# A change to a kernel

A Trainium2 kernel in Tile. Each change is traced through the code before it is run; then its result is given, and at the end why.

## The inputs

The reference program's inputs, by name, type and shape:

~~~text
L0_attn_x: float32 [8, 1024, 256]
L0_attn_Wq: float32 [16, 256, 64]
L0_attn_Wk: float32 [16, 256, 64]
L0_attn_Wv: float32 [16, 256, 64]
L0_attn_Wp: float32 [1024, 256]
L0_attn_bp: float32 [256]
L0_attn_rel_table: float32 [33, 16]
L0_ffn_W_r: float32 [256, 256]
L0_ffn_W_k: float32 [256, 256]
L0_ffn_W_v: float32 [256, 256]
L0_ffn_mu_r: float32 [256]
L0_ffn_mu_k: float32 [256]
~~~

## The kernel

This version passes the check below. Parts that the changes do not touch are left out, as marked.

~~~python
from contextlib import ExitStack
import concourse.bass as bass
import concourse.tile as tile
from concourse import mybir
from concourse.masks import make_identity
from concourse._compat import with_exitstack
F32 = mybir.dt.float32
AF = mybir.ActivationFunctionType
ALU = mybir.AluOpType
AX = mybir.AxisListType
PSUM = bass.MemoryType.PSUM
EPS = 1e-5
MAX_REL = 16
MASKED = -1e30
STEPS = ((7, 1), (6, 0), (5, 3), (4, 2))
HOP = 0.25
LANDING = 2.5
SWITCH = 0.2
ISSUE = 0.66
RECORD = {512: 0.24, 384: 0.195, 256: 0.145, 128: 0.092}
class Buf:
    def __init__(self, ring, name):
        self.ring, self.name = ring, name
        self.maker, self.tile, self.writers, self.users = None, None, [], []
        self.old = ring.owners[-ring.n] if len(ring.owners) >= ring.n else None
        self.before = ring.owners[-1] if ring.owners else None
        ring.owners.append(self)
class Ring:
    def __init__(self, pool, shape, tag, n):
        self.pool, self.shape, self.tag, self.n, self.owners = pool, shape, tag, n, []
    def __call__(self, name):
        return Buf(self, name)
class Task:
    def __init__(self, eng, cost, fn, prio, mode, banks):
        self.eng, self.cost, self.fn, self.prio, self.mode = eng, cost, fn, prio, mode
        self.banks, self.held, self.readers = banks, [], [0] * banks
        self.deps, self.makes, self.frees = [], [], []
        self.users, self.left, self.ready, self.end = [], 0, 0.0, None
class Planner:
    def __init__(self, banks, between):
        self.between = between
        self.tasks = []
        self.ready = {e: [] for e in ("pe", "sp", "act", "dve", "pool")}
        self.free = dict.fromkeys(self.ready, 0.0)
        self.mode, self.gate = None, None
        self.bank_free = dict.fromkeys(range(banks), 0.0)
    def add(self, eng, cost, fn, *deps, w=(), r=(), prio=0.0, mode="full", banks=0, frees=None):
        t = Task(eng, cost, fn, prio, mode, banks)
        t.deps = list(deps)
        if self.gate is not None:
            t.deps.append(self.gate)
        for b in r:
            b, part = b if isinstance(b, tuple) else (b, None)
            t.deps += [d for p, d in b.writers if part is None or p == part]
            b.users.append(t)
        for b in w:
            b, part = b if isinstance(b, tuple) else (b, None)
            if b.maker is None:
                b.maker = t
                t.makes.append(b)
                if b.old is not None:
                    t.deps.append(b.old.users)
                if b.before is not None:
                    t.deps.append(b.before.maker)
            elif b.maker is not t:
                t.deps.append(b.maker)
            if frees is not None and b.old is not None:
                frees[0].deps.append(b.old.users)
            if frees is not None and b.maker is not t and (frees[0], 0) not in b.maker.frees:
                frees[0].deps.append(b.maker)
            b.writers.append((part, t))
            b.users.append(t)
        if frees is not None:
            t.deps.append(frees[0])
            t.frees.append(frees)
            frees[0].readers[frees[1]] += 1
        self.tasks.append(t)
        return t
# ... lines 79 to 100 left out
    def run(self):
        new, self.tasks = self.tasks, []
        for t in new:
            deps = set()
            for d in t.deps:
                deps.update(d if isinstance(d, list) else [d])
            for d in deps - {t}:
                if d.end is None:
                    d.users.append(t)
                    t.left += 1
                else:
                    t.ready = max(t.ready, self.seen(d, t))
        for t in new:
            if not t.left:
                self.ready[t.eng].append(t)
        for _ in new:
            picks = list(filter(None, map(self.pick, self.ready)))
            if not picks:
                self.between(min(self.bank_free, key=self.bank_free.get))
                self.mode = "full"
                picks = list(filter(None, map(self.pick, self.ready)))
            start, t = min(picks, key=lambda g: g[0])
            self.ready[t.eng].remove(t)
            if t.eng == "pe":
                start += SWITCH * self.switch(t)
                self.mode = t.mode
            t.held = sorted(self.bank_free, key=self.bank_free.get)[: t.banks]
            for i in t.held:
                del self.bank_free[i]
            for b in t.makes:
                b.tile = b.ring.pool.tile(
                    b.ring.shape, F32, tag=b.ring.tag, name=b.name, bufs=b.ring.n
                )
            t.fn()
            t.end = self.free[t.eng] = start + t.cost
            for d, i in t.frees:
                d.readers[i] -= 1
                if not d.readers[i]:
                    self.bank_free[d.held[i]] = t.end + HOP
            for u in t.users:
                u.ready = max(u.ready, self.seen(t, u))
                u.left -= 1
                if not u.left:
                    self.ready[u.eng].append(u)
# ... lines 145 to 161 left out
):
    nc = tc.nc
    B, T, C = x.shape
    H, _, D = Wq.shape
    P = 128
    NT = T // P
    NC = C // P
    NPAIR = H // 2
    NCP = NT // 2
    CT = 2 * P
    HB = 512
    BW = P + MAX_REL
    WL = P - 1 + BW
    QD = 32
    NQ = P // QD
    QSCALE = D**-0.5
    NS = len(STEPS)
    assert (NT, NC) == (8, 2)
    const = ctx.enter_context(tc.tile_pool(name="const", bufs=1))
    ctx.enter_context(tc.manual_schedule())
    ident = const.tile([P, P], F32, name="ident")
    make_identity(nc, ident)
    wp_sb = const.tile([P, NPAIR, C], F32, name="wp_sb")
    wrT = const.tile([P, NC, C], F32, name="wrT")
    wkT = const.tile([P, NC, C], F32, name="wkT")
    wvT = const.tile([P, NC, C], F32, name="wvT")
    bp_bc = const.tile([P, C], F32, name="bp_bc")
    mu = const.tile([P, 2, NC], F32, name="mu")
    onem = const.tile([P, 2, NC], F32, name="onem")
    bm = const.tile([P, H, BW], F32, name="bm")
    mhalf = const.tile([P, 2], F32, name="mhalf")
    nc.gpsimd.memset(mhalf, -0.5)
    dram = ctx.enter_context(tc.tile_pool(name="dram", bufs=1, space=bass.MemoryType.DRAM))
    ps_l = ctx.enter_context(tc.tile_pool(name="ps_l", bufs=1, space=PSUM))
    ps_m = ctx.enter_context(tc.tile_pool(name="ps_m", bufs=1, space=PSUM))
    small = ctx.enter_context(tc.tile_pool(name="small", bufs=4))
    ins = ctx.enter_context(tc.tile_pool(name="ins", bufs=1))
    acts = ctx.enter_context(tc.tile_pool(name="acts", bufs=1))
    bank = [ps_m.tile([P, HB], F32, name=f"pm{i}") for i in range(4)]
# ... lines 201 to 204 left out
    add = plan.add
    def pm(t, i=0):
        return bank[t.held[i]]
    def halves(t, i=0):
        return pm(t, i).rearrange("p (k f) -> p k f", k=2)
    rows2 = [P, 2, C]
    R = {
        "xin": Ring(ins, rows2, "xin", 1),
        "xre": Ring(ins, rows2, "xre", 1),
        "wq": Ring(ins, [P, NC, P], "wq", 1),
        "wk": Ring(ins, [P, NC, P], "wk", 1),
        "wv": Ring(ins, [P, 2, NC, D], "wv", 1),
        "xn": Ring(acts, rows2, "xn", 1),
        "yn": Ring(acts, rows2, "yn", 1),
        "ao": Ring(acts, rows2, "ao", 1),
        "f": Ring(acts, rows2, "f", 1),
        "xkr": Ring(acts, [P, NC, CT], "xkr", 1),
        "xr": Ring(acts, [P, NC, CT], "xr", 1),
        "ynT": Ring(acts, [P, NC, CT + 1], "ynT", 1),
        "q": Ring(acts, [P, T], "q", 2),
        "k": Ring(acts, [P, T], "k", 2),
        "v": Ring(acts, [P, NT, P], "v", 2),
        "sl": Ring(ps_l, [P, 2, T], "sl", 1),
        "pl": Ring(acts, [P, T], "pl", 3),
        "ph": Ring(acts, [P, HB], "ph", 4),
        "carry": Ring(small, [P, NC], "carry", 2),
    }
    for n in ("ve", "nm", "rs", "nb"):
        R[n] = Ring(small, [P, 2], n, 4)
    for n in ("nmax", "rcp"):
        R[n] = Ring(small, [P, 2], n, 6)
    R["tot"] = Ring(small, [P, 2], "tot", 6)
    for c in range(NCP):
        R["oT", c] = Ring(acts, [P, CT], f"oT{c}", NPAIR)
        R["y", c] = Ring(acts, rows2, f"y{c}", 1)
    for g in range(2):
        R["xnT", g] = Ring(acts, [P, NC, HB], f"xnT{g}", 2)
    def rows_of(t, b, c):
        return t[b, c * CT : (c + 1) * CT, :].rearrange("(n p) c -> p n c", p=P)
    def load_rows(buf, b, c, prio):
        add(
            "sp",
            ISSUE,
            lambda: nc.sync.dma_start(buf.tile, rows_of(x, b, c)),
            w=[buf],
            prio=prio,
        )
    weights = {}
    def load_wqk(u, prio):
        pr = units[u][1]
        for name, w in (("q", Wq), ("k", Wk)):
            buf = weights[u, name] = R["w" + name](f"w{name}_{u}")
            def go(buf=buf, w=w):
                for cc in range(NC):
                    nc.sync.dma_start(
                        buf.tile[:, cc, :].rearrange("p (h d) -> p h d", d=D),
                        w[2 * pr : 2 * pr + 2, cc * P : (cc + 1) * P, :].rearrange(
                            "h p d -> p h d"
                        ),
                    )
            add("sp", 2 * ISSUE, go, w=[buf], prio=prio)
    def load_wv(u, prio):
        pr = units[u][1]
        buf = weights[u, "v"] = R["wv"](f"wv_{u}")
        def go():
            nc.sync.dma_start(
                buf.tile.rearrange("p h c d -> p (h c) d"),
                Wv[2 * pr : 2 * pr + 2].rearrange("h (c p) d -> p (h c) d", p=P),
            )
        add("sp", ISSUE, go, w=[buf], prio=prio)
    def norm_stats(src, what, prio):
        ve, nm = R["ve"](f"ve_{what}"), R["nm"](f"nm_{what}")
        def go():
            st = small.tile([P, 2, 6], F32, tag="st", name=f"st_{what}")
            mv = small.tile([P, 2, 2], F32, tag="mv", name=f"mv_{what}")
            for i in range(2):
                nc.vector.bn_stats(st[:, i, :], src.tile[:, i, :])
            for i in range(2):
                nc.vector.bn_aggr(mv[:, i, :], st[:, i, :])
            nc.vector.tensor_scalar(ve.tile, mv[:, :, 1], EPS, None, ALU.add)
            nc.vector.tensor_scalar(nm.tile, mv[:, :, 0], -1.0, None, ALU.mult)
        add("dve", 1.4, go, r=[src], w=[ve, nm], prio=prio + 0.5)
        return ve, nm
    def normed(dst, src, rn, what, prio):
        ve, nm = rn
        rs, nb = R["rs"](f"rs_{what}"), R["nb"](f"nb_{what}")
        def power():
            nc.gpsimd.tensor_tensor(rs.tile, ve.tile, mhalf, ALU.pow)
            nc.gpsimd.tensor_tensor(nb.tile, nm.tile, rs.tile, ALU.mult)
        add("pool", 1.0, power, r=[ve, nm], w=[rs, nb], prio=prio + 0.3)
        def go():
            for i in range(2):
                nc.gpsimd.tensor_scalar(
                    dst.tile[:, i, :],
                    src.tile[:, i, :],
                    rs.tile[:, i : i + 1],
                    nb.tile[:, i : i + 1],
                    ALU.mult,
                    ALU.add,
                )
        return add("pool", 1.1, go, r=[src, rs, nb], w=[dst], prio=prio + 0.3)
    def plus(dst, other, prio):
        def go():
            nc.gpsimd.tensor_tensor(dst.tile, dst.tile, other.tile, ALU.add)
        add("pool", 1.3, go, r=[dst, other], w=[dst], prio=prio + 0.3)
    def turned(dst, view, src, prio, part=None):
        def go():
            for k in range(2):
                for cc in range(NC):
                    nc.tensor.transpose(
                        halves(t)[:, cc, k * P : (k + 1) * P],
                        src.tile[:, k, cc * P : (cc + 1) * P],
                        ident,
                    )
# ... lines 319 to 326 left out
        )
    def stages_in(b, c, first=False):
        box = {}
        def s0(prio):
            box["x"] = (R["y", c] if first else R["xin"])(f"xin_{b}_{c}")
            load_rows(box["x"], b, c, prio)
        def s1(prio):
            box["rn"] = norm_stats(box["x"], f"in_{b}_{c}", prio)
        def s2(prio):
            box["xn"] = R["xn"](f"xn_{b}_{c}")
            normed(box["xn"], box["x"], box["rn"], f"in_{b}_{c}", prio)
        def s3(prio):
            g, i = divmod(c, 2)
            if i == 0:
                xnT[b, g] = R["xnT", g](f"xnT_{b}_{g}")
            turned(xnT[b, g], lambda t: t[:, :, i * CT : (i + 1) * CT], box["xn"], prio)
        return [s0, s1, s2, s3]
    def stages_out(b, c):
        box = {}
        def mm(k, prio):
            def go():
                for pr in range(NPAIR):
                    nc.tensor.matmul(
                        pm(t)[:, :C],
                        oT[b, pr, c].tile[:, k * P : (k + 1) * P],
                        wp_sb[:, pr, :],
                        start=(pr == 0),
                        stop=(pr == NPAIR - 1),
                    )
            t = add(
                "pe",
                3.6,
                go,
                wp_done,
                r=[oT[b, pr, c] for pr in range(NPAIR)],
                prio=prio + 0.5,
                banks=1,
            )
            add(
                "dve",
                0.35,
                lambda: nc.vector.tensor_tensor(
                    box["ao"].tile[:, k, :], pm(t)[:, :C], bp_bc, ALU.add
                ),
                w=[box["ao"]],
                frees=(t, 0),
                prio=prio - 0.3,
            )
        def s0(prio):
            box["ao"] = R["ao"](f"ao_{b}_{c}")
            mm(0, prio)
        def s1(prio):
            mm(1, prio)
            box["rn"] = norm_stats(box["ao"], f"ao_{b}_{c}", prio)
            box["x"] = R["xre"](f"xre_{b}_{c}")
            load_rows(box["x"], b, c, prio)
        def s2(prio):
            ys[b, c] = R["y", c](f"y_{b}_{c}")
            normed(ys[b, c], box["ao"], box["rn"], f"ao_{b}_{c}", prio)
            plus(ys[b, c], box["x"], prio)
        return [s0, s1, s2]
    def stages_ffn(b, c):
        box = {}
        def s0(prio):
            box["rn"] = norm_stats(ys[b, c], f"y_{b}_{c}", prio)
        def s1(prio):
            box["yn"] = R["yn"](f"yn_{b}_{c}")
            normed(box["yn"], ys[b, c], box["rn"], f"y_{b}_{c}", prio)
        def s2(prio):
            ynT = box["ynT"] = R["ynT"](f"ynT_{b}_{c}")
            if c == 0:
# ... lines 398 to 409 left out
            if c + 1 < NCP:
                new = carry[b, c] = R["carry"](f"carry_{b}_{c}")
                add(
                    "pool",
                    0.15,
                    lambda: nc.gpsimd.tensor_copy(new.tile, ynT.tile[:, :, CT]),
                    r=[ynT],
                    w=[new],
                    prio=prio,
                )
        def s3(prio):
            for w, name, tag in ((1, "xk", "xkr"), (0, "xr", "xr")):
                buf = box[name] = R[tag](f"{name}_{b}_{c}")
                def go(w=w, buf=buf):
                    for cc in range(NC):
                        nc.scalar.mul(
                            buf.tile[:, cc, :],
                            box["ynT"].tile[:, cc, 0:CT],
                            onem[:, w, cc : cc + 1],
                        )
                add("act", 0.6, go, r=[box["ynT"]], w=[buf], prio=prio + 0.5)
        def s4(prio):
            for w, name in ((1, "xk"), (0, "xr")):
                buf = box[name]
                def go(w=w, buf=buf):
                    for cc in range(NC):
                        nc.vector.scalar_tensor_tensor(
                            buf.tile[:, cc, :],
                            box["ynT"].tile[:, cc, 1 : CT + 1],
                            mu[:, w, cc : cc + 1],
                            buf.tile[:, cc, :],
                            ALU.mult,
                            ALU.add,
                        )
                add("dve", 0.8, go, r=[box["ynT"], buf], w=[buf], prio=prio + 0.5)
        def s5(prio):
            def go():
                for kk in range(NC):
                    for cc in range(NC):
                        nc.tensor.matmul(
                            halves(t)[:, kk, :],
                            wkT[:, cc, kk * P : (kk + 1) * P],
                            box["xk"].tile[:, cc, :],
                            start=(cc == 0),
                            stop=(cc == NC - 1),
                        )
            t = add("pe", 1.85, go, r=[box["xk"]], prio=prio + 0.5, banks=1)
            ka = box["ka"] = R["ynT"](f"ka_{b}_{c}")
            add(
                "act",
                0.5,
                lambda: nc.scalar.activation(ka.tile[:, :, :CT], halves(t), AF.Relu),
                w=[ka],
                frees=(t, 0),
# ... lines 464 to 475 left out
        def second(lhs, w, prio):
            def go():
                for kk in range(2):
                    for cc in range(NC):
                        nc.tensor.matmul(
                            halves(t)[:, kk, :],
                            lhs.tile[:, cc, kk * P : (kk + 1) * P],
                            w[:, cc, :],
                            start=(cc == 0),
                            stop=(cc == NC - 1),
                        )
            t = add("pe", 1.85, go, r=[lhs], prio=prio + 0.5, banks=1)
            return t
        def s6(prio):
            t = second(box["xr"], wrT, prio)
            r = box["r"] = R["xkr"](f"r_{b}_{c}")
            add(
                "act",
                0.5,
                lambda: nc.scalar.activation(r.tile, halves(t), AF.Tanh, scale=0.5),
                w=[r],
                frees=(t, 0),
                prio=prio - 0.2,
            )
        def s7(prio):
            t = second(box["ka"], wvT, prio)
            f = box["f"] = R["f"](f"f_{b}_{c}")
            add(
                "dve",
                0.65,
                lambda: nc.vector.scalar_tensor_tensor(
                    f.tile, box["r"].tile, 1.0, halves(t), ALU.add, ALU.mult
                ),
                r=[box["r"]],
                w=[f],
                frees=(t, 0),
                prio=prio - 0.3,
            )
# ... lines 514 to 527 left out
    NU = len(units)
    xnT, oT, ys, carry = {}, {}, {}, {}
    qkv, dd, blk = {}, {}, {}
    def do_qk(u, name, g, prio):
        if u >= NU:
            return
        b = units[u][0]
        if (u, name) not in qkv:
            qkv[u, name] = R[name](f"{name}_{u}")
        w, src, dst = weights[u, name], xnT[b, g], qkv[u, name]
        def go():
            for cc in range(NC):
                nc.tensor.matmul(
                    pm(t),
                    w.tile[:, cc, :],
                    src.tile[:, cc, :],
                    start=(cc == 0),
                    stop=(cc == NC - 1),
                )
        t = add("pe", 1.72, go, r=[w, src], prio=prio, banks=1)
        add(
            "act",
            0.5,
            lambda: nc.scalar.mul(
                dst.tile[:, g * HB : (g + 1) * HB], pm(t), QSCALE if name == "q" else 1.0
            ),
            w=[(dst, g)],
            frees=(t, 0),
            prio=prio - 0.5,
        )
    def do_v(u, g, prio):
        if u >= NU:
            return
        b = units[u][0]
        if (u, "v") not in qkv:
            qkv[u, "v"] = R["v"](f"v_{u}")
        w, src, dst = weights[u, "v"], xnT[b, g], qkv[u, "v"]
        n = NT // 2
        def view():
            return pm(t).rearrange("p (k f) -> p k f", f=P)
        def go():
            for k in range(n):
                for cc in range(NC):
                    nc.tensor.matmul(
                        view()[:, k, :],
                        src.tile[:, cc, k * P : (k + 1) * P],
                        w.tile[:, :, cc, :],
                        start=(cc == 0),
                        stop=(cc == NC - 1),
                    )
        t = add("pe", 1.9, go, r=[w, src], prio=prio, banks=1)
        add(
            "act",
            0.5,
            lambda: nc.scalar.copy(dst.tile[:, g * n : (g + 1) * n, :], view()),
            w=[(dst, g)],
            frees=(t, 0),
            prio=prio - 0.5,
        )
    def do_scores(u, tb, prio):
        n = (tb + 1) * P
        big = n > HB
        pr = units[u][1]
# ... lines 591 to 593 left out
        def s(hh):
            return sl.tile[:, hh, :] if big else pm(t, hh)
        def go():
            for c0 in range(0, n, HB):
                c1 = min(n, c0 + HB)
                for hh in range(2):
                    rows = slice(hh * D, (hh + 1) * D)
                    nc.tensor.matmul(
                        s(hh)[:, c0:c1],
                        q.tile[rows, tb * P : (tb + 1) * P],
                        k.tile[rows, c0:c1],
                        start=True,
                        stop=True,
                    )
# ... lines 608 to 628 left out
        for hh in range(2):
# ... lines 630 to 666 left out
        for hh in range(2):
# ... lines 668 to 671 left out
            p = z["p"][hh]
            add("pool", 0.2 + n / 1160, scale, r=[p, rcp], w=[p], prio=prio)
        return z
    def turn_long(z, prio):
        tb, n, u = z["tb"], z["n"], z["u"]
        k = tb // 2
        state = blk.setdefault(k, {"turns": [], "move": []})
        for hh in range(2):
            p = z["p"][hh]
            def go(hh=hh, p=p):
                nc.vector.transpose(
                    blocks[k][:, : tb + 1, :, tb % 2, hh, :].rearrange("p a r j -> p (a r) j"),
                    p.tile[:, :n].rearrange("p (a j) -> p a j", j=QD),
                )
            state["turns"].append(
                add("dve", 0.1 + n / 960, go, *state["move"], r=[p], prio=prio)
            )
        if tb % 2 == 0:
            d = dd[u, k] = Rd["dl"](f"d_{u}_{k}")
            def move():
                for r in range(NQ):
                    for q in range(NQ):
                        nc.sync.dma_start(
                            d.tile[r * QD : (r + 1) * QD, : 2 * k + 2, q, :, :, :].rearrange(
                                "p a t h j -> p a (t h j)"
                            ),
                            blocks[k][q * QD : (q + 1) * QD, :, r, :, :, :].rearrange(
                                "p a t h j -> p a (t h j)"
                            ),
                        )
            m = add("sp", 16 * ISSUE, move, *state["turns"], w=[d], prio=prio)
            blk[k] = {"turns": [], "move": [m]}
    def turn_short(z, prio):
        tb, u, ps = z["tb"], z["u"], z["p"]
        k, m = tb // 2, tb + 1
        if tb % 2:
            dd[u, k] = Rd[f"dh{k}"](f"d_{u}_{k}")
        d = dd[u, k]
        def turn(heads):
            def view():
                return pm(t).rearrange("p (a j) -> p a j", j=P)
            def go():
                for i, hh in enumerate(heads):
                    for j in range(m):
                        nc.tensor.transpose(
                            view()[:, i * m + j, :], ps[hh].tile[:, j * P : (j + 1) * P], ident
                        )
            def place():
                if len(heads) == 2:
                    dst = d.tile[:, :m, tb % 2, :, :]
                    src = view()[:, : 2 * m, :].rearrange("p (h a) j -> p a h j", h=2)
                else:
                    dst, src = d.tile[:, :m, tb % 2, heads[0], :], view()[:, :m, :]
                nc.scalar.copy(dst, src)
            t = add(
                "pe",
                0.11 * m * len(heads),
                go,
                r=[ps[hh] for hh in heads],
                prio=prio + 0.2,
                mode="turn",
                banks=1,
            )
            add(
                "act",
                0.07 + len(heads) * m * P * 0.00081,
                place,
                w=[d],
                frees=(t, 0),
                prio=prio - 0.2,
            )
        for heads in [(0, 1)] if 2 * m * P <= HB else [(0,), (1,)]:
            turn(heads)
    def do_av(couples, prio):
        def go():
            for i, (u, k) in enumerate(couples):
                d, v, acc = dd[u, k].tile, qkv[u, "v"].tile, pm(t, i)
                long = 2 * k + 2 > NT // 2
                for jt in range(2 * k + 2):
                    for hh in range(2):
                        rows = slice(hh * D, (hh + 1) * D)
                        if not long:
                            t0 = 0 if jt <= 2 * k else 1
                            dst = acc[rows, t0 * P : CT].rearrange("p (t j) -> p t j", j=P)
                            src = d[:, jt, t0:2, hh, :]
                        elif jt <= 2 * k:
                            dst = acc[rows, :CT].rearrange("p (g j) -> p g j", j=QD)
                            src = d[:, jt, :, :, hh, :].rearrange("p q t j -> p (q t) j")
                        else:
                            dst = acc[rows, :CT].rearrange("p (q t j) -> p q t j", t=2, j=QD)
                            dst = dst[:, :, 1, :]
                            src = d[:, jt, :, 1, hh, :]
                        nc.tensor.matmul(
                            dst,
                            v[:, jt, rows],
                            src,
                            start=(jt == 0),
                            stop=(jt == 2 * k + 1),
                        )
        t = add(
            "pe",
            sum((2 * k + 1) * 0.445 + 0.26 for _, k in couples),
            go,
            r=[dd[c] for c in couples]
            + [(qkv[u, "v"], g) for u, k in couples for g in range(k // 2 + 1)],
            prio=prio + 0.1,
            mode="cols",
            banks=len(couples),
        )
        def save(i, u, k):
            b, pr = units[u]
            o = oT[b, pr, k] = R["oT", k](f"oT_{u}_{k}")
            def go():
                src = pm(t, i)[:, :CT]
                if 2 * k + 2 > NT // 2:
                    nc.scalar.copy(
                        o.tile.rearrange("p (t q j) -> p t q j", t=2, j=QD),
                        src.rearrange("p (q t j) -> p t q j", t=2, j=QD),
                    )
                else:
                    nc.scalar.copy(o.tile, src)
            add("act", 0.3, go, w=[o], frees=(t, i), prio=prio - 0.2)
        for i, (u, k) in enumerate(couples):
            save(i, u, k)
    def start_lists(lists, prio, lag):
        n = max(len(s) + i * lag for i, s in enumerate(lists))
        for j in range(n):
            for i, s in enumerate(lists):
                if 0 <= j - i * lag < len(s):
                    s[j - i * lag](prio)
    soft = {}
    with tc.tile_pool(name="prep", bufs=1) as prep:
        tab = prep.tile([P, MAX_REL + 1, H], F32, name="tab")
# ... lines 805 to 809 left out
        for src in (W_r, W_k, W_v):
            raw = prep.tile([P, NC, C], F32, tag="raw", name="raw", bufs=3)
# ... lines 812 to 816 left out
        line = prep.tile([P, H, WL], F32, name="line")
        nc.gpsimd.memset(line[:, :, 0:P], 0.0)
        nc.gpsimd.memset(line[:, :, P + MAX_REL : WL], MASKED)
        skew = dram.tile([P, H * WL], F32, name="skew")
# ... lines 821 to 863 left out
        for half in range(2):
# ... lines 865 to 871 left out
        )
        def turn_weights(raw, dst, scale):
            def go():
                for cc in range(NC):
                    for kk in range(NC):
                        nc.tensor.transpose(
                            halves(t)[:, cc, kk * P : (kk + 1) * P],
                            raw[:, kk, cc * P : (cc + 1) * P],
                            ident,
                        )
            t = add("pe", 0.44, go, soft[0, 1]["scores"], mode="turn", banks=1)
            add("act", 0.5, lambda: nc.scalar.mul(dst, halves(t), scale), frees=(t, 0), prio=-0.5)
        for raw, dst, scale in zip(raws, (wrT, wkT, wvT), (1.0, 1.0, 0.5)):
            turn_weights(raw, dst, scale)
        plan.run()
    turnp = ctx.enter_context(tc.tile_pool(name="turnp", bufs=1))
    blocks = {}
    for k in (2, 3):
        blocks[k] = turnp.tile([P, 2 * k + 2, NQ, 2, 2, QD], F32, name=f"blocks{k}")
        nc.vector.memset(blocks[k][:, 2 * k + 1, :, 0, :, :], 0.0)
    Rd = {
        "dl": Ring(turnp, [P, NT, NQ, 2, 2, QD], "dl", 1),
        "dh0": Ring(turnp, [P, 2, 2, 2, P], "dh0", 1),
        "dh1": Ring(turnp, [P, 4, 2, 2, P], "dh1", 1),
    }
    LAST = NU * NS
    ahead = {}
    def later(step, stages):
        for i, s in enumerate(stages):
            ahead.setdefault(step + i, []).append(s)
    for b in range(B):
        end = (b + 1) * NPAIR * NS
        if b + 1 < B:
            for i, c in enumerate((0, 3, 1, 2)):
                later(end + 2 * i, stages_out(b, c))
            for c in range(NCP):
                later(end + 3 + 6 * c, stages_ffn(b, c))
                later(end - NPAIR * NS + 6 + 4 * c, stages_in(b + 1, c))
    for m in range(LAST):
        u, st = divmod(m, NS)
        if m + 1 < LAST:
            nu, nst = divmod(m + 1, NS)
            for half in range(2):
                soft[m + 1, half] = do_scores(nu, STEPS[nst][half], m)
        if st == 1 and u > 0:
            do_av([(u - 1, 2), (u - 1, 1)], m)
        if st == 3:
            do_av([(u, 3), (u, 0)], m)
            if u + 2 < NU:
                load_wqk(u + 2, m)
            if u + 1 < NU:
                load_wv(u + 1, m)
        if m + 1 < LAST:
            plan.gate = soft[m + 1, 0]["scores"]
        for s in ahead.pop(m, []):
            s(m)
        plan.gate = None
        turn_long(soft.pop((m, 0)), m)
        turn_short(soft.pop((m, 1)), m)
        if st == 0:
            do_v(u, 0, m + 0.3)
            do_qk(u + 1, "k", 0, m + 0.4)
            do_qk(u + 1, "k", 1, m + 0.6)
        elif st == 1:
            do_qk(u + 1, "q", 1, m + 0.4)
        elif st == 2:
            do_qk(u + 1, "q", 0, m + 0.4)
            do_v(u, 1, m + 0.3)
    b = B - 1
    do_av([(NU - 1, 2), (NU - 1, 1)], LAST)
    start_lists([stages_out(b, c) for c in (0, 3, 1, 2)], LAST, 2)
    start_lists([stages_ffn(b, c) for c in range(NCP)], LAST, 3)
    plan.run()
_INS = [
    "L0_attn_x",
# ... lines 947 to 958 left out
_OUTS = [((8, 1024, 256), "float32")]
def kernel(**inputs):
# ... lines 961 to 967 left out
    for name in _INS:
        a = _np.ascontiguousarray(inputs[name])
        arrays[f"in_{name}_dram"] = a
        args.append(nc.dram_tensor(f"in_{name}_dram", a.shape, _mybir.dt.from_np(a.dtype), kind="ExternalInput").ap())
    for i, (shape, dtype) in enumerate(_OUTS):
        dt = _mybir.dt.from_np(_np.dtype(dtype))
        args.append(nc.dram_tensor(f"out_{i}_dram", shape, dt, kind="ExternalOutput").ap())
# ... lines 975 to 980 left out
~~~

## The check

Each version is built for the chip and then run in the instruction-level simulator with its race detector on. The run must end, and the outputs must be finite and agree with the reference within bounds. A version can fail by a data race, a semaphore race, a deadlock, NaN or inf, wrong values, a read of memory that it has not written, or a refusal by the build. The simulator fills memory that was never written with NaN and refuses most reads of bytes that still belong to an earlier tile. Tile gives a tile its slot at its first write; tiles of one tag take their slots in the order in which the code first writes them, while other ready work may be reordered; a deadlock over slots is found when the kernel is built.

## Change 1, to the kernel above

~~~diff
--- before.py
+++ after.py
@@ -13,14 +13,15 @@
 MAX_REL = 16
 MASKED = -1e30
 STEPS = ((7, 1), (6, 0), (5, 3), (4, 2))
+GROUPS = ({3: 0, 0: 8}, {2: 0, 1: 6})
 HOP = 0.25
 LANDING = 2.5
 SWITCH = 0.2
 ISSUE = 0.66
 RECORD = {512: 0.24, 384: 0.195, 256: 0.145, 128: 0.092}
 class Buf:
-    def __init__(self, ring, name):
-        self.ring, self.name = ring, name
+    def __init__(self, ring, name, view):
+        self.ring, self.name, self.view = ring, name, view
         self.maker, self.tile, self.writers, self.users = None, None, [], []
         self.old = ring.owners[-ring.n] if len(ring.owners) >= ring.n else None
         self.before = ring.owners[-1] if ring.owners else None
@@ -28,8 +29,8 @@
 class Ring:
     def __init__(self, pool, shape, tag, n):
         self.pool, self.shape, self.tag, self.n, self.owners = pool, shape, tag, n, []
-    def __call__(self, name):
-        return Buf(self, name)
+    def __call__(self, name, view=None):
+        return Buf(self, name, view)
 class Task:
     def __init__(self, eng, cost, fn, prio, mode, banks):
         self.eng, self.cost, self.fn, self.prio, self.mode = eng, cost, fn, prio, mode
@@ -131,6 +132,8 @@
                 b.tile = b.ring.pool.tile(
                     b.ring.shape, F32, tag=b.ring.tag, name=b.name, bufs=b.ring.n
                 )
+                if b.view is not None:
+                    b.tile = b.view(b.tile)
             t.fn()
             t.end = self.free[t.eng] = start + t.cost
             for d, i in t.frees:
@@ -167,7 +170,9 @@
     NT = T // P
     NC = C // P
     NPAIR = H // 2
+    HP = NPAIR // 2
     NCP = NT // 2
+    NA = NT + 2
     CT = 2 * P
     HB = 512
     BW = P + MAX_REL
@@ -216,26 +221,25 @@
         "wv": Ring(ins, [P, 2, NC, D], "wv", 1),
         "xn": Ring(acts, rows2, "xn", 1),
         "yn": Ring(acts, rows2, "yn", 1),
-        "ao": Ring(acts, rows2, "ao", 1),
-        "f": Ring(acts, rows2, "f", 1),
         "xkr": Ring(acts, [P, NC, CT], "xkr", 1),
         "xr": Ring(acts, [P, NC, CT], "xr", 1),
         "ynT": Ring(acts, [P, NC, CT + 1], "ynT", 1),
         "q": Ring(acts, [P, T], "q", 2),
         "k": Ring(acts, [P, T], "k", 2),
-        "v": Ring(acts, [P, NT, P], "v", 2),
+        "v": Ring(acts, [P, NT, P], "v", 1),
         "sl": Ring(ps_l, [P, 2, T], "sl", 1),
         "pl": Ring(acts, [P, T], "pl", 3),
         "ph": Ring(acts, [P, HB], "ph", 4),
         "carry": Ring(small, [P, NC], "carry", 2),
     }
     for n in ("ve", "nm", "rs", "nb"):
-        R[n] = Ring(small, [P, 2], n, 4)
+        for what in ("in", "ao", "y", "f"):
+            R[n, what] = Ring(small, [P, 2], f"{n}_{what}", 2)
     for n in ("nmax", "rcp"):
         R[n] = Ring(small, [P, 2], n, 6)
     R["tot"] = Ring(small, [P, 2], "tot", 6)
     for c in range(NCP):
-        R["oT", c] = Ring(acts, [P, CT], f"oT{c}", NPAIR)
+        R["oT", c] = Ring(acts, [P, CT], f"oT{c}", HP + 1)
         R["y", c] = Ring(acts, rows2, f"y{c}", 1)
     for g in range(2):
         R["xnT", g] = Ring(acts, [P, NC, HB], f"xnT{g}", 2)
@@ -273,7 +277,7 @@
             )
         add("sp", ISSUE, go, w=[buf], prio=prio)
     def norm_stats(src, what, prio):
-        ve, nm = R["ve"](f"ve_{what}"), R["nm"](f"nm_{what}")
+        ve, nm = (R[n, what.split("_")[0]](f"{n}_{what}") for n in ("ve", "nm"))
         def go():
             st = small.tile([P, 2, 6], F32, tag="st", name=f"st_{what}")
             mv = small.tile([P, 2, 2], F32, tag="mv", name=f"mv_{what}")
@@ -287,7 +291,7 @@
         return ve, nm
     def normed(dst, src, rn, what, prio):
         ve, nm = rn
-        rs, nb = R["rs"](f"rs_{what}"), R["nb"](f"nb_{what}")
+        rs, nb = (R[n, what.split("_")[0]](f"{n}_{what}") for n in ("rs", "nb"))
         def power():
             nc.gpsimd.tensor_tensor(rs.tile, ve.tile, mhalf, ALU.pow)
             nc.gpsimd.tensor_tensor(nb.tile, nm.tile, rs.tile, ALU.mult)
@@ -341,52 +345,61 @@
                 xnT[b, g] = R["xnT", g](f"xnT_{b}_{g}")
             turned(xnT[b, g], lambda t: t[:, :, i * CT : (i + 1) * CT], box["xn"], prio)
         return [s0, s1, s2, s3]
-    def stages_out(b, c):
-        box = {}
-        def mm(k, prio):
+    def project_out(b, c, part, prio):
+        prs = range(part * HP, (part + 1) * HP)
+        if part == 0:
+            ys[b, c] = R["y", c](f"y_{b}_{c}")
+        y = ys[b, c]
+        def one(k):
             def go():
-                for pr in range(NPAIR):
+                for pr in prs:
                     nc.tensor.matmul(
                         pm(t)[:, :C],
                         oT[b, pr, c].tile[:, k * P : (k + 1) * P],
                         wp_sb[:, pr, :],
-                        start=(pr == 0),
-                        stop=(pr == NPAIR - 1),
+                        start=(pr == prs[0]),
+                        stop=(pr == prs[-1]),
                     )
             t = add(
                 "pe",
-                3.6,
+                1.85,
                 go,
                 wp_done,
-                r=[oT[b, pr, c] for pr in range(NPAIR)],
+                r=[oT[b, pr, c] for pr in prs],
                 prio=prio + 0.5,
                 banks=1,
             )
+            def plus_old():
+                dst = y.tile[:, k, :]
+                nc.vector.tensor_tensor(dst, pm(t)[:, :C], bp_bc if part == 0 else dst, ALU.add)
             add(
                 "dve",
                 0.35,
-                lambda: nc.vector.tensor_tensor(
-                    box["ao"].tile[:, k, :], pm(t)[:, :C], bp_bc, ALU.add
-                ),
-                w=[box["ao"]],
+                plus_old,
+                r=[] if part == 0 else [y],
+                w=[y],
                 frees=(t, 0),
                 prio=prio - 0.3,
             )
+        for k in range(2):
+            one(k)
+    def stages_out(b, c):
         def s0(prio):
-            box["ao"] = R["ao"](f"ao_{b}_{c}")
-            mm(0, prio)
-        def s1(prio):
-            mm(1, prio)
-            box["rn"] = norm_stats(box["ao"], f"ao_{b}_{c}", prio)
-            box["x"] = R["xre"](f"xre_{b}_{c}")
-            load_rows(box["x"], b, c, prio)
-        def s2(prio):
-            ys[b, c] = R["y", c](f"y_{b}_{c}")
-            normed(ys[b, c], box["ao"], box["rn"], f"ao_{b}_{c}", prio)
-            plus(ys[b, c], box["x"], prio)
-        return [s0, s1, s2]
+            project_out(b, c, 1, prio)
+            rn = norm_stats(ys[b, c], f"ao_{b}_{c}", prio)
+            xre = R["xre"](f"xre_{b}_{c}")
+            load_rows(xre, b, c, prio)
+            normed(ys[b, c], ys[b, c], rn, f"ao_{b}_{c}", prio + 1)
+            plus(ys[b, c], xre, prio + 1)
+        return [s0]
     def stages_ffn(b, c):
         box = {}
+        def buf(name, tag, spare):
+            if b < B - 1:
+                return R[tag](f"{name}_{b}_{c}")
+            return R[spare](
+                f"{name}_{b}_{c}", lambda t: t[:, : NC * CT].rearrange("p (k f) -> p k f", k=NC)
+            )
         def s0(prio):
             box["rn"] = norm_stats(ys[b, c], f"y_{b}_{c}", prio)
         def s1(prio):
@@ -418,30 +431,30 @@
                     prio=prio,
                 )
         def s3(prio):
-            for w, name, tag in ((1, "xk", "xkr"), (0, "xr", "xr")):
-                buf = box[name] = R[tag](f"{name}_{b}_{c}")
-                def go(w=w, buf=buf):
+            for w, name, tag, spare in ((1, "xk", "xkr", "pl"), (0, "xr", "xr", "ph")):
+                dst = box[name] = buf(name, tag, spare)
+                def go(w=w, dst=dst):
                     for cc in range(NC):
                         nc.scalar.mul(
-                            buf.tile[:, cc, :],
+                            dst.tile[:, cc, :],
                             box["ynT"].tile[:, cc, 0:CT],
                             onem[:, w, cc : cc + 1],
                         )
-                add("act", 0.6, go, r=[box["ynT"]], w=[buf], prio=prio + 0.5)
+                add("act", 0.6, go, r=[box["ynT"]], w=[dst], prio=prio + 0.5)
         def s4(prio):
             for w, name in ((1, "xk"), (0, "xr")):
-                buf = box[name]
-                def go(w=w, buf=buf):
+                dst = box[name]
+                def go(w=w, dst=dst):
                     for cc in range(NC):
                         nc.vector.scalar_tensor_tensor(
-                            buf.tile[:, cc, :],
+                            dst.tile[:, cc, :],
                             box["ynT"].tile[:, cc, 1 : CT + 1],
                             mu[:, w, cc : cc + 1],
-                            buf.tile[:, cc, :],
+                            dst.tile[:, cc, :],
                             ALU.mult,
                             ALU.add,
                         )
-                add("dve", 0.8, go, r=[box["ynT"], buf], w=[buf], prio=prio + 0.5)
+                add("dve", 0.8, go, r=[box["ynT"], dst], w=[dst], prio=prio + 0.5)
         def s5(prio):
             def go():
                 for kk in range(NC):
@@ -454,7 +467,7 @@
                             stop=(cc == NC - 1),
                         )
             t = add("pe", 1.85, go, r=[box["xk"]], prio=prio + 0.5, banks=1)
-            ka = box["ka"] = R["ynT"](f"ka_{b}_{c}")
+            ka = box["ka"] = buf("ka", "ynT", "k")
             add(
                 "act",
                 0.5,
@@ -488,7 +501,7 @@
             return t
         def s6(prio):
             t = second(box["xr"], wrT, prio)
-            r = box["r"] = R["xkr"](f"r_{b}_{c}")
+            r = box["r"] = buf("r", "xkr", "q")
             add(
                 "act",
                 0.5,
@@ -499,14 +512,14 @@
             )
         def s7(prio):
             t = second(box["ka"], wvT, prio)
-            f = box["f"] = R["f"](f"f_{b}_{c}")
+            f = box["f"] = box["r"]
             add(
                 "dve",
                 0.65,
                 lambda: nc.vector.scalar_tensor_tensor(
-                    f.tile, box["r"].tile, 1.0, halves(t), ALU.add, ALU.mult
+                    f.tile, f.tile, 1.0, halves(t), ALU.add, ALU.mult
                 ),
-                r=[box["r"]],
+                r=[f],
                 w=[f],
                 frees=(t, 0),
                 prio=prio - 0.3,
@@ -672,95 +685,56 @@
             p = z["p"][hh]
             add("pool", 0.2 + n / 1160, scale, r=[p, rcp], w=[p], prio=prio)
         return z
-    def turn_long(z, prio):
+    def turn(z, prio):
         tb, n, u = z["tb"], z["n"], z["u"]
         k = tb // 2
-        state = blk.setdefault(k, {"turns": [], "move": []})
-        for hh in range(2):
-            p = z["p"][hh]
-            def go(hh=hh, p=p):
+        g = 0 if k in GROUPS[0] else 1
+        a0 = GROUPS[g][k]
+        state = blk.setdefault(g, {"turns": [], "move": []})
+        def one(hh, p):
+            def go():
                 nc.vector.transpose(
-                    blocks[k][:, : tb + 1, :, tb % 2, hh, :].rearrange("p a r j -> p (a r) j"),
+                    blocks[g][:, a0 : a0 + tb + 1, :, tb % 2, hh, :].rearrange(
+                        "p a r j -> p (a r) j"
+                    ),
                     p.tile[:, :n].rearrange("p (a j) -> p a j", j=QD),
                 )
             state["turns"].append(
                 add("dve", 0.1 + n / 960, go, *state["move"], r=[p], prio=prio)
             )
-        if tb % 2 == 0:
-            d = dd[u, k] = Rd["dl"](f"d_{u}_{k}")
-            def move():
-                for r in range(NQ):
-                    for q in range(NQ):
-                        nc.sync.dma_start(
-                            d.tile[r * QD : (r + 1) * QD, : 2 * k + 2, q, :, :, :].rearrange(
-                                "p a t h j -> p a (t h j)"
-                            ),
-                            blocks[k][q * QD : (q + 1) * QD, :, r, :, :, :].rearrange(
-                                "p a t h j -> p a (t h j)"
-                            ),
-                        )
-            m = add("sp", 16 * ISSUE, move, *state["turns"], w=[d], prio=prio)
-            blk[k] = {"turns": [], "move": [m]}
-    def turn_short(z, prio):
-        tb, u, ps = z["tb"], z["u"], z["p"]
-        k, m = tb // 2, tb + 1
-        if tb % 2:
-            dd[u, k] = Rd[f"dh{k}"](f"d_{u}_{k}")
-        d = dd[u, k]
-        def turn(heads):
-            def view():
-                return pm(t).rearrange("p (a j) -> p a j", j=P)
-            def go():
-                for i, hh in enumerate(heads):
-                    for j in range(m):
-                        nc.tensor.transpose(
-                            view()[:, i * m + j, :], ps[hh].tile[:, j * P : (j + 1) * P], ident
-                        )
-            def place():
-                if len(heads) == 2:
-                    dst = d.tile[:, :m, tb % 2, :, :]
-                    src = view()[:, : 2 * m, :].rearrange("p (h a) j -> p a h j", h=2)
-                else:
-                    dst, src = d.tile[:, :m, tb % 2, heads[0], :], view()[:, :m, :]
-                nc.scalar.copy(dst, src)
-            t = add(
-                "pe",
-                0.11 * m * len(heads),
-                go,
-                r=[ps[hh] for hh in heads],
-                prio=prio + 0.2,
-                mode="turn",
-                banks=1,
-            )
-            add(
-                "act",
-                0.07 + len(heads) * m * P * 0.00081,
-                place,
-                w=[d],
-                frees=(t, 0),
-                prio=prio - 0.2,
-            )
-        for heads in [(0, 1)] if 2 * m * P <= HB else [(0,), (1,)]:
-            turn(heads)
-    def do_av(couples, prio):
+        for hh in range(2):
+            one(hh, z["p"][hh])
+    def shuffle(u, g, prio):
+        d = dd[u, g] = R["d"](f"d_{u}_{g}")
+        def move():
+            for r in range(NQ):
+                for q in range(NQ):
+                    nc.sync.dma_start(
+                        d.tile[r * QD : (r + 1) * QD, :, q, :, :, :].rearrange(
+                            "p a t h j -> p a (t h j)"
+                        ),
+                        blocks[g][q * QD : (q + 1) * QD, :, r, :, :, :].rearrange(
+                            "p a t h j -> p a (t h j)"
+                        ),
+                    )
+        m = add("sp", 16 * ISSUE, move, *blk[g]["turns"], w=[d], prio=prio)
+        blk[g] = {"turns": [], "move": [m]}
+    def do_av(u, g, prio):
+        if not 0 <= u < NU:
+            return
         def go():
-            for i, (u, k) in enumerate(couples):
-                d, v, acc = dd[u, k].tile, qkv[u, "v"].tile, pm(t, i)
-                long = 2 * k + 2 > NT // 2
+            for i, (k, a0) in enumerate(GROUPS[g].items()):
+                d, v, acc = dd[u, g].tile, qkv[u, "v"].tile, pm(t, i)
                 for jt in range(2 * k + 2):
                     for hh in range(2):
                         rows = slice(hh * D, (hh + 1) * D)
-                        if not long:
-                            t0 = 0 if jt <= 2 * k else 1
-                            dst = acc[rows, t0 * P : CT].rearrange("p (t j) -> p t j", j=P)
-                            src = d[:, jt, t0:2, hh, :]
-                        elif jt <= 2 * k:
+                        if jt <= 2 * k:
                             dst = acc[rows, :CT].rearrange("p (g j) -> p g j", j=QD)
-                            src = d[:, jt, :, :, hh, :].rearrange("p q t j -> p (q t) j")
+                            src = d[:, a0 + jt, :, :, hh, :].rearrange("p q t j -> p (q t) j")
                         else:
                             dst = acc[rows, :CT].rearrange("p (q t j) -> p q t j", t=2, j=QD)
                             dst = dst[:, :, 1, :]
-                            src = d[:, jt, :, 1, hh, :]
+                            src = d[:, a0 + jt, :, 1, hh, :]
                         nc.tensor.matmul(
                             dst,
                             v[:, jt, rows],
@@ -770,29 +744,29 @@
                         )
         t = add(
             "pe",
-            sum((2 * k + 1) * 0.445 + 0.26 for _, k in couples),
+            sum((2 * k + 1) * 0.445 + 0.26 for k in GROUPS[g]),
             go,
-            r=[dd[c] for c in couples]
-            + [(qkv[u, "v"], g) for u, k in couples for g in range(k // 2 + 1)],
+            r=[dd[u, g]] + [(qkv[u, "v"], h) for h in range(2)],
             prio=prio + 0.1,
             mode="cols",
-            banks=len(couples),
-        )
-        def save(i, u, k):
+            banks=2,
+        )
+        def save(i, k):
             b, pr = units[u]
             o = oT[b, pr, k] = R["oT", k](f"oT_{u}_{k}")
-            def go():
-                src = pm(t, i)[:, :CT]
-                if 2 * k + 2 > NT // 2:
-                    nc.scalar.copy(
-                        o.tile.rearrange("p (t q j) -> p t q j", t=2, j=QD),
-                        src.rearrange("p (q t j) -> p t q j", t=2, j=QD),
-                    )
-                else:
-                    nc.scalar.copy(o.tile, src)
-            add("act", 0.3, go, w=[o], frees=(t, i), prio=prio - 0.2)
-        for i, (u, k) in enumerate(couples):
-            save(i, u, k)
+            add(
+                "act",
+                0.3,
+                lambda: nc.scalar.copy(
+                    o.tile.rearrange("p (t q j) -> p t q j", t=2, j=QD),
+                    pm(t, i)[:, :CT].rearrange("p (q t j) -> p t q j", t=2, j=QD),
+                ),
+                w=[o],
+                frees=(t, i),
+                prio=prio - 0.2,
+            )
+        for i, k in enumerate(GROUPS[g]):
+            save(i, k)
     def start_lists(lists, prio, lag):
         n = max(len(s) + i * lag for i, s in enumerate(lists))
         for j in range(n):
@@ -885,15 +859,12 @@
             turn_weights(raw, dst, scale)
         plan.run()
     turnp = ctx.enter_context(tc.tile_pool(name="turnp", bufs=1))
-    blocks = {}
-    for k in (2, 3):
-        blocks[k] = turnp.tile([P, 2 * k + 2, NQ, 2, 2, QD], F32, name=f"blocks{k}")
-        nc.vector.memset(blocks[k][:, 2 * k + 1, :, 0, :, :], 0.0)
-    Rd = {
-        "dl": Ring(turnp, [P, NT, NQ, 2, 2, QD], "dl", 1),
-        "dh0": Ring(turnp, [P, 2, 2, 2, P], "dh0", 1),
-        "dh1": Ring(turnp, [P, 4, 2, 2, P], "dh1", 1),
-    }
+    blocks = []
+    for g in range(2):
+        blocks.append(turnp.tile([P, NA, NQ, 2, 2, QD], F32, name=f"blocks{g}"))
+        for k, a0 in GROUPS[g].items():
+            nc.vector.memset(blocks[g][:, a0 + 2 * k + 1, :, 0, :, :], 0.0)
+    R["d"] = Ring(turnp, [P, NA, NQ, 2, 2, QD], "d", 2)
     LAST = NU * NS
     ahead = {}
     def later(step, stages):
@@ -901,24 +872,31 @@
             ahead.setdefault(step + i, []).append(s)
     for b in range(B):
         end = (b + 1) * NPAIR * NS
+        mid = end - HP * NS
+        for i, c in enumerate((0, 3, 1, 2)):
+            later(mid + 3 + i, [lambda prio, b=b, c=c: project_out(b, c, 0, prio)])
         if b + 1 < B:
             for i, c in enumerate((0, 3, 1, 2)):
-                later(end + 2 * i, stages_out(b, c))
+                later(end + 1 + 2 * i, stages_out(b, c))
             for c in range(NCP):
-                later(end + 3 + 6 * c, stages_ffn(b, c))
-                later(end - NPAIR * NS + 6 + 4 * c, stages_in(b + 1, c))
+                ffn = stages_ffn(b, c)
+                later(end + 6 + 3 * c, [lambda prio, ffn=ffn: start_lists([ffn], prio, 1)])
+                later(end - 15 + 2 * c, stages_in(b + 1, c))
     for m in range(LAST):
         u, st = divmod(m, NS)
         if m + 1 < LAST:
             nu, nst = divmod(m + 1, NS)
             for half in range(2):
                 soft[m + 1, half] = do_scores(nu, STEPS[nst][half], m)
-        if st == 1 and u > 0:
-            do_av([(u - 1, 2), (u - 1, 1)], m)
+        if st == 0:
+            do_av(u - 1, 0, m)
+        if st == 2:
+            do_av(u - 1, 1, m)
+            do_v(u, 0, m + 0.3)
         if st == 3:
-            do_av([(u, 3), (u, 0)], m)
             if u + 2 < NU:
                 load_wqk(u + 2, m)
+            do_v(u, 1, m + 0.3)
             if u + 1 < NU:
                 load_wv(u + 1, m)
         if m + 1 < LAST:
@@ -926,21 +904,24 @@
         for s in ahead.pop(m, []):
             s(m)
         plan.gate = None
-        turn_long(soft.pop((m, 0)), m)
-        turn_short(soft.pop((m, 1)), m)
+        for half in range(2):
+            turn(soft.pop((m, half)), m)
+        if st % 2:
+            shuffle(u, st // 2, m)
         if st == 0:
-            do_v(u, 0, m + 0.3)
             do_qk(u + 1, "k", 0, m + 0.4)
             do_qk(u + 1, "k", 1, m + 0.6)
         elif st == 1:
             do_qk(u + 1, "q", 1, m + 0.4)
         elif st == 2:
             do_qk(u + 1, "q", 0, m + 0.4)
-            do_v(u, 1, m + 0.3)
     b = B - 1
-    do_av([(NU - 1, 2), (NU - 1, 1)], LAST)
-    start_lists([stages_out(b, c) for c in (0, 3, 1, 2)], LAST, 2)
-    start_lists([stages_ffn(b, c) for c in range(NCP)], LAST, 3)
+    for g in range(2):
+        do_av(NU - 1, g, LAST)
+    for c in (0, 3, 1, 2):
+        start_lists([stages_out(b, c)], LAST + 0.1 * c, 1)
+    for c in range(NCP):
+        start_lists([stages_ffn(b, c)], LAST + 0.1 * c, 1)
     plan.run()
 _INS = [
     "L0_attn_x",
~~~

### Trace

1. Hunks in order.
   - `GROUPS`, and a `view` on `Buf`/`Ring`, applied in `run` after `pool.tile`.
   - New `HP`, `NA`. Rings "ao" and "f" go. "v" drops to 1 slot, "oT" to `HP + 1`. The norm rings split by kind, 2 slots each.
   - `project_out` runs in two parts into "y". `stages_out` becomes one stage, normalising y in place.
   - `stages_ffn` uses spare rings pl, ph, k and q in the last batch, and f becomes r's tile.
   - `turn_long`/`turn_short` become `turn` plus `shuffle`. `do_av` takes `(u, g)`.
   - `blocks` becomes two tiles of `NA` rows, and ring "d" has 2 slots.
   - The main loop and the tail are reordered.

2. Sizes. `project_out` is costed 1.85 where the old full sum was 3.6, and a 256-column matmul is costed near 0.445, which implies NPAIR = 8, H = 16, HP = 4. The batch step `end` is then 32(b+1). The rows `hh * D` filling 128 partitions give D = 64.

3. Space: does it fit? Turnp used 28 KiB of blocks plus 16 + 4 + 8 KiB of d. It now uses four tiles of 10·512·4 = 20480 B, or 81920 B, which is 24 KiB more. In bytes, with 32-byte padding:
   - const: 512 + 8192 + 6144 + 1024 + 32 + 32 + 9216 + 32 = 25184.
   - ins: 7168.
   - acts: xn, yn, xkr, xr 8192; ynT 2080; q, k 16384; v 4096; pl 12288; ph 8192; oT 20480; y 8192; xnT 16384; together 96288.
   - small: norm 1024; nmax, rcp, tot 576; carry 64; st 256; mv 128; together 2048.
   - Sum: 25184 + 7168 + 96288 + 2048 + 81920 = 212608.

   The Trainium skill's SBUF page gives 224 KiB active less 16 KiB of descriptor scratch, about 208 KiB, or about 212,800 B. By the printed tiles it fits with about 200 B to spare. The left-out lines (do_scores among them) could hold another small tile, so this closes only for what is printed. The prep pool ends before turnp opens.

4. Row indices in `turn`. For g = 0, k=3 takes rows 0–7 and k=0 rows 8–9. For g = 1, k=2 takes 0–5 and k=1 takes 6–9. Tb 7 writes rows 0–7 with t=1, and tb 6 writes 0–6 with t=0. Row 7, t=0 comes from the memset at `a0 + 2 * k + 1`. The same memset covers row 9 for k=0, row 5 for k=2 and row 9 for k=1. So `shuffle` reads no unwritten row. Merging "(a r)" is legal: the r step is 128 and the a step is 512 elements.

5. Does the shuffle place keys correctly? The 32×32 transpose leaves key j in partition 32q+j at block (a, r), holding the queries of quadrant q. `move` copies partitions q, column r into partitions r, column q. So d is [key, a, q, t, h, query]. `do_av` reads it as (q t j), and `save` turns (q t j) into (t q j) for every k. For k=0, jt=0 writes all 256 columns with start and jt=1 adds only t=1 with stop. The heads lie on different quadrants, so per the skill's PSUM page one head's start does not clear the other's bits. The values agree.

6. Are turns and moves ordered? St 0 and st 1 add four turns each to `blk[0]`. At st=1 `shuffle(u, 0)` depends on all eight, and the next unit's turns carry `*state["move"]`. At st=3 the same happens for g=1. Ring "d" alternates g0, g1, so `d(u,0).old` is `d(u-1,0)`. Its reader `do_av(u-1, 0)` was added at st=0, before the shuffle at st=1. For g=1 the reader is at st=2 and the shuffle at st=3. No cycle.

7. V with one slot. At u, st=2, `do_av(u - 1, 1, m)` is added before `do_v(u, 0, ...)`. The new maker and, through `frees`, its matmul task depend on `b.old.users`, so both AV groups of u−1 finish first. Those AVs need v(u−1), written at st 2 and 3 of u−1, and `do_av(u-1, 0)` comes at the following st 0. `load_wv(u + 1)` follows `do_v(u, 1)`, and the wv ring waits for its readers.

8. Can five oT slots deadlock? For b=0, pr 0–3 are saved by steps 16 (k=3,0) and 18 (k=2,1). Part 0 is added at mid+3 to mid+6, steps 19–22, in the order c = 0,3,1,2. Pr 5, the sixth tile, is saved at 24/26 and waits for part 0. Pr 7 is saved at end and end+2; part 1 runs at end+1 (c=0), +3 (c=3), +5 (c=1) and +7 (c=2). In the next batch pr 0 takes the spare slot at end+4/+6. Pr 1, at end+8/+10, needs pr 4 freed by part 1. The gates on those parts reach only scores up to end+8, whose turns wait on moves and AVs from end+6 or before. No task waits on a later one that waits back.

9. Y with one slot. `y[b,c]` now begins at mid+3, and its old owner `y[b-1,c]` was last used by the ffn added at end(b−1)+15 at the latest, which is mid−1. For b=0 the old owner is the first input tile. Part 0 is registered for every b, the last included, so `ys` exists for the tail's `stages_out`. In part 1, `r=[y]` depends on all earlier writers. Its add has one PSUM and one SBUF input, which is legal on VectorE.

10. In-place norm. `add` gives a later writer no dependency on plain readers. Could `normed` overwrite y before the statistics read it? `normed` reads rs, written by `power`, which reads ve, written by `norm_stats`; the chain closes it. `plus` reads y and so follows every writer.

11. F as r. The `second` shape is [128, kk, 256] with CT = C = 256, so tiles match. The matmul of s7 gains a dependency on r's maker through `frees`, and the add reads `r=[f]`. The next `xk` on ring xkr waits for f's users. The lines that consume f afterwards are left out in part; `box["f"]` keeps its name. Any norm named "f_…" has a ring in the new table.

12. Spare rings. `t[:, : NC * CT]` takes 512 columns: pl, k and q have 1024 and ph has exactly 512. They are created in the tail after all attention owners, so the first on each ring wait for scores or turns already added, and the later ones on pl, k and q for users of the tail's own earlier tiles. Xk and xr are written in full by `mul` before being read, and ka and r by the activations.

13. Inputs of the next batch. `stages_in` starts at end−15+2c; s3 lands at end−12, −10, −8, −6. The first `do_qk` of the new batch is at end−4, so `xnT` keys exist. With two slots, xnT of b+2 waits for users of b.

14. Norm rings with two slots. The ao norms are made in the order c=0,3,1,2 and consumed in the same order; ffn norms go by c. Every maker depends on the previous one, so slot order equals code order.

15. Weighing. No fault followed from the printed lines. What remains is the space margin of about 200 B, which a hidden tile could break. The riskiest access is the one-slot v, closed by the new maker and its matmul task depending on `b.old.users`. The forecast is that the version passes, with a build refusal over space as the likeliest alternative.

Verdict before the run: it passes the check (chance of passing: 79 in 100).

### Result

The version passed the check. It also gave the right result on a Trainium2 chip.

## Why change 1 passed

A near version read memory that it had not written, or went out of bounds:

~~~text
RuntimeError: Attempt to read data for sbuf tensor xnT_1_1_2342 (id: 515) accessed memory that's partially uninitialized
~~~

From that version to this one:

~~~diff
--- before.py
+++ after.py
@@ -882,5 +882,5 @@
                 ffn = stages_ffn(b, c)
                 later(end + 6 + 3 * c, [lambda prio, ffn=ffn: start_lists([ffn], prio, 1)])
-                later(end - 12 + 2 * c, stages_in(b + 1, c))
+                later(end - 15 + 2 * c, stages_in(b + 1, c))
     for m in range(LAST):
         u, st = divmod(m, NS)
~~~

The place that could break most easily is the input pipeline of the next batch. `add` gives a reader dependencies only on writers already listed: `t.deps += [d for p, d in b.writers if part is None or p == part]`. A writer added later is not waited for. This rule comes from the code. `xnT[b, 1]` has two writers, s3 for c=2 and for c=3, so both must be added before the first `do_qk` on it.

The first unit of batch 1 is u=8. Its `do_qk(u + 1, "k", 1, m + 0.6)` is added while u=7, st=0, at m=28, which is end−4. With `later(end - 15 + 2 * c, stages_in(b + 1, c))`, s3 lands at end−12+2c. That is 24 for c=2 and 26 for c=3, both before 28.

With `end - 12` in the near version, s3 lands at 27 and 29. At 28 only c=2 is listed, so the matmul reads all 512 columns with half of them owed to a task it does not wait for. The message fits: `xnT_1_1` is batch 1, group 1, and "partially uninitialized". It does not name the reading instruction; the k projection of unit 8 is the likely one. In the kernel before the change, `later(end - NPAIR * NS + 6 + 4 * c, ...)` put the c=3 writer at 21.

The trace in hindsight. The forecast was right. Step 13 decided it: it put s3 at "end−12, −10, −8, −6" against the first `do_qk` at end−4, and both recount correctly. It did not state why code order matters, namely that `add` ignores writers added later, and step 15 ranked the one-slot v as riskier. The result settles the margin of about 200 B of step 3: no tile in the left-out lines broke it. Steps 9 and 11 leaned on left-out lines for the first input tile and for the consumers of f; step 2 inferred NPAIR = 8 from costs.

To carry over. When a change moves the steps at which stages are added to a planner that takes a reader's dependencies only from writers already listed, check that every partial writer of a buffer is added before its first reader, counting the last stage and the last chunk.
